# A change to a kernel

A Trainium2 kernel in raw Bass. Each change is traced through the code before it is run; then its result is given, and at the end why.

## The inputs

From the reference program:

~~~python
kernel_name = 'mk_sandwich_d2_jaxref_r8_bc1ee3'
~~~

The reference program's inputs, by name, type and shape:

~~~text
L0_attn_x: float32 [16, 256, 128]
L0_attn_Wq: float32 [128, 128]
L0_attn_Wk1: float32 [128, 128]
L0_attn_Wk2: float32 [128, 128]
L0_attn_Wv: float32 [128, 128]
L0_attn_Wo: float32 [128, 128]
L0_attn_lambda_logit: float32 [16]
L0_ffn_wqkv: float32 [2, 128, 1536]
L0_ffn_q_scale: float32 [2, 64]
L0_ffn_k_scale: float32 [2, 64]
L0_ffn_wo: float32 [2, 512, 128]
L0_ffn_ln_g: float32 [2, 128]
L0_ffn_ln_b: float32 [2, 128]
L0_ffn_w1: float32 [2, 128, 682]
L0_ffn_b1: float32 [2, 682]
L0_ffn_w2: float32 [2, 341, 128]
L0_ffn_b2: float32 [2, 128]
L1_attn_A: float32 [32, 32]
L1_attn_Bm: float32 [32, 32]
L1_attn_C: float32 [128, 32]
L1_attn_D: float32 [128]
L1_attn_W_in: float32 [32, 128]
L1_attn_b_in: float32 [32]
L1_ffn_router_w: float32 [8, 128]
L1_ffn_w_gate: float32 [8, 128, 256]
L1_ffn_w_up: float32 [8, 128, 256]
L1_ffn_w_down: float32 [8, 256, 128]
~~~

## The kernel

This version passes the check below. Parts that the changes do not touch are left out, as marked.

~~~python
import concourse.bass as bass
from concourse import mybir
from contextlib import ExitStack
FP32 = mybir.dt.float32
BF16 = mybir.dt.bfloat16
ALU = mybir.AluOpType
ACT = mybir.ActivationFunctionType
AX = mybir.AxisListType
P = 128
D = 128
BATCH = 16
T = 256
QT = T // P
# ... lines 14 to 21 stand in the diff
    def __init__(self, sem, per, base=0):
        super().__init__(sem, per, base)
# ... lines 24 to 29 stand in the diff
        return self.k
    def wait(self, k):
        self.eng.wait_ge(self.sem, self.at(self.pair, self.half, k))
    def last(self):
# ... lines 34 to 39 stand in the diff
CHAIN_A = 62
CHAIN_B = 10
CHAIN_F = 2
CHAIN_M, CHAIN_M_PRE = 13, 10
def differential_attention(nc, X, consts, weights):
    H, HD = 16, 8
    GH = 4
# ... lines 47 to 50 left out
    with ExitStack() as ctx:
        sb = lambda name, shape, dt=FP32: ctx.enter_context(nc.sbuf_tensor("a_" + name, shape, dt))
        ps = lambda name, shape: ctx.enter_context(nc.psum_tensor("a_" + name, shape, FP32))
        sem = lambda name: nc.alloc_semaphore("a_" + name)
# ... lines 55 to 83 left out
        USES, PRE = 9, 5
        misc_full = Signal(sem("misc_full"), USES, PRE)
        misc_free = Signal(sem("misc_free"), USES, PRE)
# ... lines 87 to 95 left out
        xn_ready = Signal(sem("xn_ready"), 1, 1)
        var_ready = Signal(sem("var_ready"), 2, 1)
        rs_ready = Signal(sem("rs_ready"), 2, 1)
        den_ready = Signal(sem("den_ready"), 1)
        added = Signal(sem("added"), 1)
        zeroed = sem("zeroed")
        own = Chain(sem("own"), CHAIN_A, 4)
        block = ctx.enter_context(nc.Block())
# ... lines 104 to 109 stand in the diff
                pool.memset(tile[:], 1.0 if tile in (Z, ab) else 0.0).then_inc(zeroed, 1)
            def rstd(which, pair, half, k):
                pool.wait_ge(var_ready.sem, var_ready.at(pair, half, k))
                pool.tensor_tensor(rs[:, which, :], mv[:, which, :, 1], minus_half[:, 0:QT], ALU.pow)\
                    .then_inc(rs_ready.sem, 1)
            def mask_heads(half):
                apart(pool, APART["pool"])
                for h in range(H):
# ... lines 118 to 124 stand in the diff
                    rstd(0, pair, half, 1)
                    rstd(1, pair, half, 2)
                    pool.wait_ge(misc_free.sem, misc_free.at(pair, half, P_Q + 1))
                    pool.wait_ge(scored.sem, scored.at(pair, half, 0))
                    mask_heads(half + 1)
            rstd(1, LAST, 0, 1)
        @block.vector
        def _(dve):
# ... lines 133 to 165 left out
            def normalise_x(xs):
# ... lines 167 to 169 left out
                ins.then_inc(xn_ready.sem, 1)
# ... lines 171 to 181 left out
            def normalise_o(pair, half, t):
                dve.wait_ge(misc_full.sem, misc_full.at(pair, half, E_OT0 + t + 1))
                dve.wait_ge(den_ready.sem, den_ready.at(pair, half, 1))
                dve.tensor_tensor(On[:, t, :].rearrange("p (h e) -> p h e", e=HD),
                                  psM[:, :].rearrange("p (h e) -> p h e", e=32)[:, :, 0:HD],
                                  den[:, t, :].unsqueeze(2).broadcast_to([P, H, HD]), ALU.mult)\
                   .then_inc(misc_free.sem, 1)
            def residual(pair, half, k):
                dve.wait_ge(rs_ready.sem, rs_ready.at(pair, half, k))
                for t in range(QT):
                    own.mark(dve.tensor_scalar(yn[:, t, :], y[:, t, :], mv[:, 1, t, 0:1], rs[:, 1, t:t + 1],
                                               ALU.subtract, ALU.mult))
                own.last()
                xs = x_of(pair, half - 1)
                dve.tensor_tensor(xs, xs, yn[:, :, :], ALU.add).then_inc(added.sem, 1)
# ... lines 197 to 207 stand in the diff
                for half in range(2):
                    own.begin(dve, pair, half)
                    for s in range(H):
                        maxima(pair, half + (s + 1) // H, (s + 1) % H)
                        if s == 0:
                            denominators(pair, half)
# ... lines 214 to 218 left out
                        if s == 7:
                            dve.wait_ge(rs_ready.sem, rs_ready.at(pair, half, 1))
                            dve.wait_ge(misc_full.sem, misc_full.at(pair, half - 1, P_XNT + 1))
                            normalise_x(x_of(pair, half + 1))
                        if s == 9:
                            dve.wait_ge(misc_free.sem, misc_free.at(pair, half, E_Y + 1))
# ... lines 225 to 232 left out
            dve.wait_ge(misc_free.sem, misc_free.at(LAST, 0, E_Y + 1))
# ... lines 234 to 236 left out
        def _(act):
# ... lines 238 to 253 left out
            def move_ot(pair, half, g):
                act.wait_ge(pved.sem, pved.at(pair, half, GH * (g + 1)))
                if g == 0:
                    act.wait_ge(misc_full.sem, misc_full.at(pair, half, E_OT1 + 1))
                act.activation(OT[:, g, :], psO[:, :], ACT.Copy).then_inc(otmoved.sem, 1)
            def copy(dst, src, full, scale=1.0):
                act.wait_ge(misc_full.sem, full)
                act.activation(dst, src, ACT.Copy, scale=scale).then_inc(misc_free.sem, 1)
            def prepare(use, p, full):
                if use == P_XNT:
                    copy(xnT[:, :], psM[:, 0:T], full)
                elif use == P_Q:
                    copy(qT[:, :], psM[:, T:512], full, SCALE)
                elif use == P_K1:
                    copy(kT[:, p, 0, :], psM[:, 0:T], full)
                elif use == P_K2:
                    copy(kT[:, p, 1, :], psM[:, T:512], full)
                elif use == P_V:
                    copy(vp[:, p, :, :, 0:HD],
                         psM[:, 0:T].rearrange("p (t h e) -> p t h e", t=QT, e=HD), full)
            act.wait_ge(zeroed, 6)
# ... lines 275 to 281 stand in the diff
                    p = (half + 1) % 2
                    for s in range(H):
                        exps(pair, half + (s + 1) // H, (s + 1) % H)
                        if s == 0:
                            move_ot(pair, half - 1, H // GH - 1)
                        evac_d(pair, half, s)
                        if s in (4, 8, 12):
                            move_ot(pair, half, s // 4 - 1)
                        if s == 6:
                            copy(OnT[:, :], psM[:, 0:T], misc_full.at(pair, half, E_ONT + 1))
                        if s == 8:
                            act.wait_ge(added.sem, added.at(pair, half, 0))
                            copy(y[:, :, :], psM[:, T:512].rearrange("p (t n) -> p t n", t=QT),
                                 misc_full.at(pair, half, E_Y + 1))
                        if 9 <= s <= 13:
# ... lines 297 to 303 left out
                            prepare(use, p, misc_full.at(pair, half, use + 1))
            move_ot(LAST, -1, H // GH - 1)
            copy(OnT[:, :], psM[:, 0:T], misc_full.at(LAST, 0, E_ONT + 1))
            act.wait_ge(added.sem, added.at(LAST, 0, 0))
            copy(y[:, :, :], psM[:, T:512].rearrange("p (t n) -> p t n", t=QT), misc_full.at(LAST, 0, E_Y + 1))
        @block.tensor
        def _(pe):
# ... lines 311 to 338 left out
            def use_misc(use, p, free):
                pe.wait_ge(misc_free.sem, free)
# ... lines 341 to 358 left out
                    ins = pe.matmul(lo, wk1[:, :], xnT[:, :], start=True, stop=True)
                elif use == P_K2:
                    ins = pe.matmul(hi, wk2[:, :], xnT[:, :], start=True, stop=True)
                else:
                    for t in range(QT):
                        ins = pe.matmul(lo[:, t * P:(t + 1) * P], xnT[:, t * P:(t + 1) * P], wv[:, :],
# ... lines 365 to 374 stand in the diff
            with pe.Fori(0, LAST) as pair:
                for half in range(2):
                    for s in range(H):
                        if s == H - 2:
                            pe.wait_ge(misc_free.sem, misc_free.at(pair, half, USES))
                        scores(pair, half + (s + 2) // H, (s + 2) % H)
                        turn(pair, half, s)
                        outputs(pair, half - 1 if s == 0 else half, (s - 1) % H)
                        if s in SCHEDULE:
# ... lines 384 to 386 left out
                            if use == P_XNT:
                                pe.wait_ge(xn_ready.sem, xn_ready.at(pair, half, 1))
                            use_misc(use, half, misc_free.at(pair, half, use))
            outputs(LAST, -1, H - 1)
            pe.wait_ge(otmoved.sem, otmoved.at(LAST, 0, 0))
            for use in (E_OT0, E_OT1, E_ONT, E_Y):
                use_misc(use, 0, misc_free.at(LAST, 0, use))
def normalise_all(nc, name, src, dst, minus_half):
    G = 8
    with ExitStack() as ctx:
        sem = lambda n: nc.alloc_semaphore(name + n)
# ... lines 398 to 400 left out
        stats, var_ready, rs_ready = sem("stats"), sem("var_ready"), sem("rs_ready")
        block = ctx.enter_context(nc.Block())
        @block.gpsimd
        def _(pool):
            with pool.Fori(0, TILES // G) as g:
                pool.wait_ge(var_ready, g + 1)
                pool.tensor_tensor(rs[:, :], mv[:, :, 1], minus_half[:, 0:G], ALU.pow).then_inc(rs_ready, 1)
        @block.vector
        def _(dve):
            with dve.Fori(0, TILES // G) as g:
                tiles = lambda a, t: a[:, bass.ds(g * G + (QT + t), 1), :]
                for t in range(G):
                    ins = dve.bn_stats(st[:, t, :], tiles(src, t)[:, 0, :])
                ins.then_inc(stats, 1)
                dve.wait_ge(stats, g * 2 + 1)
                apart(dve, APART["dve"])
                for t in range(G):
                    ins = dve.bn_aggr(mv[:, t, :], st[:, t, :])
                ins.then_inc(stats, 1)
                dve.wait_ge(stats, g * 2 + 2)
                dve.tensor_scalar(mv[:, :, 1], mv[:, :, 1], EPS_LN, None, ALU.add).then_inc(var_ready, 1)
                dve.wait_ge(rs_ready, g + 1)
                for t in range(G):
                    dve.tensor_scalar(tiles(dst, t)[:, 0, :], tiles(src, t)[:, 0, :], mv[:, t, 0:1], rs[:, t:t + 1],
                                      ALU.subtract, ALU.mult)
def add_normalised(nc, name, X, src, minus_half):
    G = 8
    with ExitStack() as ctx:
        sem = lambda n: nc.alloc_semaphore(name + n)
# ... lines 430 to 433 left out
        stats, var_ready, rs_ready, scaled = sem("stats"), sem("var_ready"), sem("rs_ready"), sem("scaled")
        block = ctx.enter_context(nc.Block())
        @block.gpsimd
        def _(pool):
            with pool.Fori(0, TILES // G) as g:
                pool.wait_ge(var_ready, g + 1)
                pool.tensor_tensor(rs[:, :], mv[:, :, 1], minus_half[:, 0:G], ALU.pow).then_inc(rs_ready, 1)
        @block.vector
        def _(dve):
            with dve.Fori(0, TILES // G) as g:
                for t in range(G):
                    ins = dve.bn_stats(st[:, t, :], src[:, bass.ds(g * G + (QT + t), 1), :][:, 0, :])
                ins.then_inc(stats, 1)
                dve.wait_ge(stats, g * 2 + 1)
                apart(dve, APART["dve"])
                for t in range(G):
                    ins = dve.bn_aggr(mv[:, t, :], st[:, t, :])
                ins.then_inc(stats, 1)
                dve.wait_ge(stats, g * 2 + 2)
                dve.tensor_scalar(mv[:, :, 1], mv[:, :, 1], EPS_LN, None, ALU.add).then_inc(var_ready, 1)
                dve.wait_ge(rs_ready, g + 1)
                for t in range(G):
                    ins = dve.tensor_scalar(yn[:, t, :], src[:, bass.ds(g * G + (QT + t), 1), :][:, 0, :],
                                            mv[:, t, 0:1], rs[:, t:t + 1], ALU.subtract, ALU.mult)
                ins.then_inc(scaled, 1)
                dve.wait_ge(scaled, g + 1)
                xs = X[:, bass.ds(g * G + QT, G), :]
                dve.tensor_tensor(xs, xs, yn[:, :, :], ALU.add)
def window_attention(nc, name, F, consts, w):
# ... lines 463 to 470 left out
    with ExitStack() as ctx:
        sb = lambda n, shape, dt=FP32: ctx.enter_context(nc.sbuf_tensor(name + n, shape, dt))
        ps = lambda n, shape: ctx.enter_context(nc.psum_tensor(name + n, shape, FP32))
        sem = lambda n: nc.alloc_semaphore(name + n)
        staged = sb("staged", [P, QT, D])
# ... lines 476 to 479 left out
        part = sb("part", [P, 2, 2 * W])
# ... lines 481 to 497 left out
        U_HT, U_WO, U_V0, U_V1, U_TQ0, U_TK0, U_TQ1, U_TK1 = range(8)
        USES, PRE = 8, 7
        PEELED = (U_HT, U_V0, U_V1, U_TQ0, U_TK0, U_TQ1, U_TK1)
        misc_full = Signal(sem("misc_full"), USES, PRE)
        misc_free = Signal(sem("misc_free"), USES, PRE)
# ... lines 503 to 508 left out
        qk_ready = Signal(sem("qk_ready"), QT, QT)
# ... lines 510 to 514 left out
        evaced = Signal(sem("evaced"), H, 2)
        pved = Signal(sem("pved"), H, 2)
        otmoved = Signal(sem("otmoved"), NP, 1)
        stage_full = Signal(sem("stage_full"), 1, 1)
        zeroed = sem("zeroed")
        own = Chain(sem("own"), CHAIN_B, 2)
        block = ctx.enter_context(nc.Block())
# ... lines 522 to 527 stand in the diff
                pool.memset(tile[:], 0.0).then_inc(zeroed, 1)
            def norms_and_sum(pair, half, t):
                pool.wait_ge(ss_ready.sem, ss_ready.at(pair, half, t + 1))
                pool.tensor_tensor(rn[:, t, :], ss[:, t, :], minus_half[:, 0:2 * H], ALU.pow).then_inc(rn_ready.sem, 1)
                pool.wait_ge(parts.sem, parts.at(pair, half, t + 1))
                pool.wait_ge(qk_ready.sem, qk_ready.at(pair, half, t))
                pool.tensor_tensor(rot[:, :], part[:, 0, :], part[:, 1, :], ALU.add).then_inc(summed.sem, 1)
            pool.tensor_copy(staged[:, :, :], f_of(0, 0)).then_inc(stage_full.sem, 1)
            for t in range(QT):
                norms_and_sum(0, -1, t)
            with pool.Fori(0, LAST) as pair:
                for half in range(2):
                    pool.wait_ge(misc_full.sem, misc_full.at(pair, half - 1, U_V0 + 1))
                    pool.tensor_copy(staged[:, :, :], f_of(pair, half + 1)).then_inc(stage_full.sem, 1)
                    for t in range(QT):
                        norms_and_sum(pair, half, t)
        @block.vector
        def _(dve):
# ... lines 546 to 560 left out
            def scale(pair, half, t, used):
                dve.wait_ge(summed.sem, summed.at(pair, half, t + 1))
                dve.wait_ge(rn_ready.sem, rn_ready.at(pair, half, t + 1))
                if used is not None:
                    dve.wait_ge(misc_full.sem, used)
                dve.tensor_tensor(qk[:, t, :].rearrange("p (h e) -> p h e", e=HD),
                                  rot[:, :].rearrange("p (h e) -> p h e", e=HD),
                                  rn[:, t, :].unsqueeze(2).broadcast_to([P, 2 * H, HD]), ALU.mult)\
                   .then_inc(qk_ready.sem, 1)
# ... lines 570 to 584 left out
                dve.tensor_scalar(d[:, s, P:384], E[:, s, P:384], rz[:, s, 1:2], None, ALU.mult)\
                   .then_inc(mixed.sem, 1)
            def residual(pair, half, full):
                dve.wait_ge(misc_full.sem, full)
                fs = f_of(pair, half - 1)
                dve.tensor_tensor(fs, psM[:, 0:T].rearrange("p (t n) -> p t n", t=QT), fs, ALU.add)\
                   .then_inc(misc_free.sem, 1)
# ... lines 592 to 603 stand in the diff
                    own.begin(dve, pair, half)
                    for s in range(H):
                        k = inverse(pair, half, s)
                        maxima(pair, half + (s + 1) // H, (s + 1) % H) if s < H - 1 else None
                        normalise(pair, half, s, k)
                        if s == 2:
                            residual(pair, half, misc_full.at(pair, half, U_WO + 1))
# ... lines 611 to 613 left out
                        if s == 4:
                            scale(pair, half, 0, misc_full.at(pair, half - 1, U_TK0 + 1))
                        if s == 6:
                            scale(pair, half, 1, misc_full.at(pair, half - 1, U_TK1 + 1))
# ... lines 618 to 620 left out
            residual(LAST, 0, misc_full.at(LAST, 0, 1))
        @block.scalar
        def _(act):
# ... lines 624 to 635 left out
            def move_ot(pair, half, g):
                act.wait_ge(pved.sem, pved.at(pair, half, GH * (g + 1)))
                if g == 0:
                    act.wait_ge(misc_full.sem, misc_full.at(pair, half, U_WO + 1))
# ... lines 640 to 644 left out
            def use_copy(use, p, full):
                act.wait_ge(misc_full.sem, full)
                if use == U_HT:
                    act.activation(hT[0:64, :], psM[0:64, 0:T], ACT.Copy)
                    ins = act.activation(hT[64:P, 1:T], psM[64:P, 0:T - 1], ACT.Copy)
                elif use in (U_V0, U_V1):
                    ins = act.activation(v[:, p, use - U_V0, :], psM[:, :], ACT.Copy)
                elif use in (U_TQ0, U_TQ1):
                    c = (use - U_TQ0) // 2 * P
                    src = psM[:, :].rearrange("p (n t) -> p n t", t=P)
                    for r in range(2):
                        rows = slice(64 * r, 64 * r + 64)
                        ins = act.activation(qm[rows, p, r::2, c:c + P], src[rows], ACT.Copy)
                else:
                    c = (use - U_TK0) // 2 * P
                    ins = act.activation(kT[:, p, :, c:c + P], psM[:, :].rearrange("p (n t) -> p n t", t=P), ACT.Copy)
                ins.then_inc(misc_free.sem, 1)
# ... lines 662 to 674 stand in the diff
                    p = (half + 1) % 2
                    copy = lambda use: use_copy(use, p, misc_full.at(pair, half, use + 1))
                    for s in range(H):
                        if s < H - 1:
                            exps(pair, half, s + 1)
                        if s == 0:
# ... lines 681 to 687 left out
                        if s == 0:
                            copy(U_HT)
                        if s == 1:
                            square(pair, half, 0)
                        if s == 3:
                            square(pair, half, 1)
                            act.wait_ge(pved.sem, pved.at(pair, half, 0))
                            copy(U_V0)
                        if s == 4:
                            copy(U_V1)
                        if s == 5:
                            act.wait_ge(scored.sem, scored.at(pair, half, 0))
                            copy(U_TQ0)
# ... lines 701 to 705 left out
        def _(pe):
# ... lines 707 to 738 left out
            def use_misc(use, free, fs=None):
                pe.wait_ge(misc_free.sem, free)
                if use == U_HT:
                    for t in range(QT):
                        ins = pe.transpose(psM[:, t * P:(t + 1) * P], fs[:, t, :], ident[:, :])
                elif use == U_WO:
                    for t in range(QT):
                        for n in range(NP):
                            ins = pe.matmul(psM[:, t * P:(t + 1) * P], OT[:, n, t * P:(t + 1) * P], wo[:, n, :],
                                            start=(n == 0), stop=(n == NP - 1))
                elif use in (U_V0, U_V1):
                    t = use - U_V0
                    ins = pe.matmul(psM[:, :], hT[:, t * P:(t + 1) * P], wv[:, :], start=True, stop=True)
                else:
                    t, a = divmod(use - U_TQ0, 2)
                    for n in range(NP):
                        ins = pe.transpose(psM[:, n * P:(n + 1) * P],
# ... lines 756 to 772 stand in the diff
                for half in range(2):
                    use = lambda u, fs=None: use_misc(u, misc_free.at(pair, half, u), fs)
                    for s in range(H):
                        if s == H - 2:
                            pe.wait_ge(qk_ready.sem, qk_ready.at(pair, half, 2))
                            use(U_TQ1)
                            use(U_TK1)
                            pe.wait_ge(misc_free.sem, misc_free.at(pair, half, USES))
# ... lines 781 to 783 left out
                        if s == 0:
                            pe.wait_ge(stage_full.sem, stage_full.at(pair, half, 1))
                            use(U_HT, staged)
# ... lines 787 to 792 left out
                        if s == 3:
                            use(U_V0)
                        if s == 4:
                            use(U_V1)
                        if s == 5:
                            pe.wait_ge(qk_ready.sem, qk_ready.at(pair, half, 1))
                            use(U_TQ0)
# ... lines 800 to 802 left out
            use_misc(U_WO, misc_free.at(LAST, 0, 0))
def feed_forward(nc, name, F, consts, w):
    NT = 4
    N = NT * P
    PAIRS = TILES // NT // 2
# ... lines 808 to 812 left out
    with ExitStack() as ctx:
        sb = lambda n, shape, dt=FP32: ctx.enter_context(nc.sbuf_tensor(name + n, shape, dt))
        ps = lambda n, shape: ctx.enter_context(nc.psum_tensor(name + n, shape, FP32))
        sem = lambda n: nc.alloc_semaphore(name + n)
# ... lines 817 to 820 left out
        xn = sb("xn", [P, NT, D])
        hT = sb("hT", [P, N])
        gg = sb("gg", [P, J, N])
        u = sb("u", [P, J, N])
        fb = sb("fb", [P, NT, D])
        psG = ps("psG", [P, J, N])
        psA = ps("psA", [P, J, N])
        psX = ps("psX", [P, N])
        psY = ps("psY", [P, N])
        shifted = Signal(sem("shifted"), 3 * 16)
        shifted_odd = Signal(sem("shifted_odd"), 3 * 16)
        g_full = Signal(sem("g_full"), J)
        a_full = Signal(sem("a_full"), J)
        gelued = Signal(sem("gelued"), J)
        gated = Signal(sem("gated"), J)
        var_ready = Signal(sem("var_ready"), 1, 1)
        rs_ready = Signal(sem("rs_ready"), 1, 1)
        xn_ready = Signal(sem("xn_ready"), 1, 1)
        x_full = Signal(sem("x_full"), 1, 1)
        h_ready = Signal(sem("h_ready"), 1, 1)
        y_full = Signal(sem("y_full"), 1)
        added = Signal(sem("added"), 1)
        fb_ready = Signal(sem("fb_ready"), 1)
        zeroed = sem("zeroed")
        own = Chain(sem("own"), CHAIN_F, 2)
        block = ctx.enter_context(nc.Block())
        def f_of(pair, half):
            return F[:, bass.ds((pair * 2 + half) * NT + QT, NT), :]
        def z_landed(eng, pair, half):
            signal = (shifted, shifted_odd)[half % 2]
# ... lines 851 to 856 stand in the diff
                sp.dma_start(z[:, p, :, 0:64], fs[:, :, 0:64]).then_inc(done, 16)
                sp.dma_start(z[1:P, p, :, 64:D], fs[0:P - 1, :, 64:D]).then_inc(done, 16)
                sp.dma_start(z[0:1, p, 1::2, 64:D], fs[P - 1:P, 0::2, 64:D]).then_inc(done, 16)
            sp.wait_ge(zeroed, 1)
            shift(0, 0)
            shift(0, 1)
            with sp.Fori(0, PAIRS - 1) as pair:
                for half in range(2):
                    sp.wait_ge(xn_ready.sem, xn_ready.at(pair, half, 0))
                    shift(pair, half + 2)
            sp.wait_ge(xn_ready.sem, xn_ready.at(PAIRS - 1, 0, 0))
            shift(PAIRS - 1, 2)
        @block.gpsimd
        def _(pool):
            pool.memset(z[0:1, :, 0::2, 64:D], 0.0).then_inc(zeroed, 1)
            def rstd(pair, half, k):
                pool.wait_ge(var_ready.sem, var_ready.at(pair, half, k))
                pool.tensor_tensor(rs[:, :], mv[:, :, 1], minus_half[:, 0:NT], ALU.pow).then_inc(rs_ready.sem, 1)
            rstd(0, 0, 0)
            with pool.Fori(0, PAIRS) as pair:
                for half in range(2):
                    rstd(pair, half, 1)
                    pool.wait_ge(added.sem, added.at(pair, half, 0))
                    pool.tensor_tensor(fb[:, :, :], f_of(pair, half), b2[:, :].unsqueeze(1).broadcast_to([P, NT, D]),
                                       ALU.add).then_inc(fb_ready.sem, 1)
        @block.vector
        def _(dve):
# ... lines 884 to 895 left out
            def normalise(pair, half, k):
                dve.wait_ge(rs_ready.sem, rs_ready.at(pair, half, k))
                if k:
                    dve.wait_ge(x_full.sem, x_full.at(pair, half, 0))
                for t in range(NT):
                    ins = dve.tensor_scalar(xn[:, t, :], z[:, (half + k) % 2, t, :], mv[:, t, 0:1], rs[:, t:t + 1],
# ... lines 902 to 910 stand in the diff
                    own.begin(dve, pair, half)
                    variance(pair, half + 1)
                    for j, m in parts:
                        dve.wait_ge(gelued.sem, gelued.at(pair, half, j + 1))
                        dve.wait_ge(a_full.sem, a_full.at(pair, half, j + 1))
                        dve.wait_ge(y_full.sem, y_full.at(pair, half, 0))
# ... lines 917 to 922 left out
                    dve.tensor_tensor(f_of(pair, half), psY[:, :].rearrange("p (t n) -> p t n", t=NT), fb[:, :, :],
                                      ALU.add).then_inc(added.sem, 1)
                    own.end()
        @block.scalar
        def _(act):
            def take_x(full):
# ... lines 929 to 935 stand in the diff
                        act.wait_ge(g_full.sem, g_full.at(pair, half, j + 1))
                        act.wait_ge(gated.sem, gated.at(pair, half, 0))
                        act.activation(gg[0:m, j, :], psG[0:m, j, :], ACT.Gelu, bias=b1[0:m, J + j:J + j + 1])\
                           .then_inc(gelued.sem, 1)
                    take_x(x_full.at(pair, half, 1))
        @block.tensor
        def _(pe):
            def turn_x(full):
                pe.wait_ge(xn_ready.sem, full)
# ... lines 945 to 951 stand in the diff
                    for j, m in parts:
                        pe.wait_ge(gelued.sem, gelued.at(pair, half, 0))
                        pe.matmul(psG[0:m, j, :], w1[:, HID + j * P:HID + j * P + m], hT[:, :], start=True, stop=True)\
                          .then_inc(g_full.sem, 1)
                        pe.wait_ge(gated.sem, gated.at(pair, half, 0))
                        pe.matmul(psA[0:m, j, :], w1[:, j * P:j * P + m], hT[:, :], start=True, stop=True)\
                          .then_inc(a_full.sem, 1)
                    turn_x(xn_ready.at(pair, half, 1))
# ... lines 960 to 966 left out
def state_space(nc, X, F, consts, w):
# ... lines 968 to 973 left out
    with ExitStack() as ctx:
        sb = lambda n, shape, dt=FP32: ctx.enter_context(nc.sbuf_tensor("s_" + n, shape, dt))
        ps = lambda n, shape: ctx.enter_context(nc.psum_tensor("s_" + n, shape, FP32))
        sem = lambda n: nc.alloc_semaphore("s_" + n)
# ... lines 978 to 991 left out
        x_full, xT_ready, u_full, u_ready = (
            sem(n) for n in ("x_full", "xT_ready", "u_full", "u_ready"))
        b_full, h_ready, level_full, p_full, p_ready = (
            sem(n) for n in ("b_full", "h_ready", "level_full", "p_full", "p_ready"))
        y_full, y_ready, var_ready, rs_ready = (sem(n) for n in ("y_full", "y_ready", "var_ready", "rs_ready"))
        own = sem("own")
        block = ctx.enter_context(nc.Block())
# ... lines 999 to 1001 left out
        def _(pool):
            for b in range(BATCH):
                pool.wait_ge(var_ready, b + 1)
                pool.tensor_tensor(rs[:, :], mv[:, :, 1], minus_half[:, 0:QT], ALU.pow).then_inc(rs_ready, 1)
        @block.scalar
        def _(act):
            for b in range(BATCH):
                act.wait_ge(x_full, b + 1)
                if b >= 2:
                    act.wait_ge(u_full, b - 1)
                act.activation(xT[:, b % 2, :], psX[:, b % 2, 0:T], ACT.Copy).then_inc(xT_ready, 1)
            for c in range(2):
                act.wait_ge(u_full, BATCH)
                act.activation(U[:, c * 512:(c + 1) * 512], psU[:, c, :], ACT.Identity, bias=bin_[:, 0:1])\
                   .then_inc(u_ready, 1)
            for l in range(LEVELS - 1):
                act.wait_ge(p_full, l + 1)
                if l >= 1:
                    act.wait_ge(level_full, 2 * l)
                act.activation(pw[:, (l + 1) % 2, :, :], psP[:, 0:T].rearrange("p (a n) -> p a n", a=2), ACT.Copy)\
                   .then_inc(p_ready, 1)
        @block.vector
        def _(dve):
# ... lines 1025 to 1039 left out
            for b in range(BATCH):
# ... lines 1041 to 1054 left out
                dve.wait_ge(rs_ready, b + 1)
# ... lines 1056 to 1064 left out
        def _(pe):
# ... lines 1066 to 1070 left out
            for b in range(BATCH):
# ... lines 1072 to 1075 left out
                ins.then_inc(x_full, 1)
# ... lines 1077 to 1105 left out
def mixture_of_experts(nc, X, F, out, consts, w):
    NT = 4
    N = NT * P
    PAIRS = TILES // NT // 2
# ... lines 1110 to 1113 left out
    with ExitStack() as ctx:
        sb = lambda n, shape, dt=FP32: ctx.enter_context(nc.sbuf_tensor("mx_" + n, shape, dt))
        ps = lambda n, shape: ctx.enter_context(nc.psum_tensor("mx_" + n, shape, FP32))
        sem = lambda n: nc.alloc_semaphore("mx_" + n)
        staged = sb("staged", [P, NT, D])
# ... lines 1119 to 1140 left out
        stage_full = Signal(sem("stage_full"), 1, 1)
        x_full = Signal(sem("x_full"), 1, 1)
# ... lines 1143 to 1154 left out
        rs_ready = Signal(sem("rs_ready"), 1)
        res_ready = Signal(sem("res_ready"), 1)
        stored = [sem("stored_even"), sem("stored_odd")]
        own = Chain(sem("own"), CHAIN_M, CHAIN_M_PRE)
        block = ctx.enter_context(nc.Block())
        def tiles(a, pair, half):
# ... lines 1161 to 1174 stand in the diff
            with pool.Fori(0, PAIRS) as pair:
                for half in range(2):
                    pool.wait_ge(x_full.sem, x_full.at(pair, half, 0))
                    pool.tensor_copy(staged[:, :, :], tiles(F, pair, half + 1)).then_inc(stage_full.sem, 1)
                    pool.wait_ge(var_ready.sem, var_ready.at(pair, half, 1))
                    pool.tensor_tensor(rs[:, :], mv[:, :, 1], minus_half[:, 0:NT], ALU.pow).then_inc(rs_ready.sem, 1)
        @block.scalar
        def _(act):
            def prepare(pair, half):
                act.wait_ge(x_full.sem, x_full.at(pair, half, 0))
                act.activation(hT[:, half % 2, :], psX[:, :], ACT.Copy).then_inc(h_ready.sem, 1)
# ... lines 1186 to 1188 left out
            prepare(0, 0)
            sigmoid_of(0, 0)
            with act.Fori(0, PAIRS) as pair:
                for half in range(2):
                    for e in range(NE):
# ... lines 1194 to 1198 left out
                        if e == 1:
                            prepare(pair, half + 1)
# ... lines 1201 to 1203 left out
        def _(dve):
# ... lines 1205 to 1259 left out
            def finish(pair, half):
# ... lines 1261 to 1267 left out
                own.mark(ins)
                own.last()
                dve.tensor_scalar(mv[:, :, 1], mv[:, :, 1], EPS_LN, None, ALU.add).then_inc(var_ready.sem, 1)
                dve.wait_ge(rs_ready.sem, rs_ready.at(pair, half, 1))
                for t in range(NT):
                    ins = dve.tensor_scalar(yn[:, t, :], Y[:, t, :], mv[:, t, 0:1], rs[:, t:t + 1],
# ... lines 1274 to 1287 stand in the diff
                    own.begin(dve, pair, half)
                    for e in range(NE):
                        for j in range(J):
                            k = e * J + j
                            dve.wait_ge(silued.sem, silued.at(pair, half, k + 1))
                            dve.wait_ge(u_full.sem, u_full.at(pair, half, k + 1))
# ... lines 1294 to 1306 left out
        def _(pe):
            def prepare(pair, half):
                pe.wait_ge(stage_full.sem, stage_full.at(pair, half, 0))
                for t in range(NT):
                    ins = pe.transpose(psX[:, t * P:(t + 1) * P], staged[:, t, :], ident[:, :])
                ins.then_inc(x_full.sem, 1)
# ... lines 1313 to 1326 left out
            prepare(0, 0)
            route(0, 0)
            with pe.Fori(0, PAIRS) as pair:
                for half in range(2):
                    x = hT[:, half % 2, :]
                    for e in range(NE):
# ... lines 1333 to 1341 left out
                        if e == 1:
                            prepare(pair, half + 1)
# ... lines 1344 to 1347 left out
def build(nc, ins, consts_in, out, stop=None):
    with ExitStack() as ctx:
        sb = lambda name, shape, dt=FP32: ctx.enter_context(nc.sbuf_tensor(name, shape, dt))
        sem = lambda name: nc.alloc_semaphore(name)
# ... lines 1352 to 1355 left out
        first.append((X[:, QT:QT + TILES, :], ins["x"].rearrange("b (t p) d -> p (b t) d", p=P)))
        wA = {}
        for k in ("Wq", "Wk1", "Wk2", "Wv", "Wo"):
            wA[k] = sb(k, [P, D])
            first.append((wA[k][:, :], ins[k]))
        consts = {}
        for k, shape, dt, group in (("ident", [P, P], FP32, first), ("identb", [P, P], BF16, first),
# ... lines 1363 to 1365 left out
            group.append((consts[k][:, :], consts_in[k]))
        neglam = consts["neglam"] = sb("neglam", [P, 16])
        first.append((neglam[:, :], ins["lambda_logit"].unsqueeze(0).broadcast_to([P, 16])))
# ... lines 1369 to 1371 left out
        for l in range(2):
# ... lines 1373 to 1383 left out
            wB.append(w)
# ... lines 1385 to 1389 left out
            wF.append(w)
        wS = {}
        for k, shape in (("W_in", [P, 32]), ("b_in", [P, 1]), ("Bm", [P, P]), ("A", [P, P]), ("AT", [P, P]),
                         ("C", [P, D])):
            wS[k] = sb("s_w" + k, shape)
            later.append((wS[k][:, :], ins["s_" + k]))
        wS["D"] = sb("s_wD", [P, D])
        later.append((wS["D"][:, :], row(ins["s_D"])))
# ... lines 1398 to 1403 left out
        with nc.Block() as block:
            @block.sync
            def _(sp):
                for dst, src in first:
                    sp.dma_start(dst, src).then_inc(loaded, 16)
                for dst, src in later:
                    sp.dma_start(dst, src).then_inc(loaded_later, 16)
                sp.wait_ge(loaded, 16 * len(first))
            @block.gpsimd
            def _(pool):
                pool.memset(minus_half[:, :], -0.5)
                pool.memset(APART["dve"], 0.0)
                pool.memset(APART["pool"], 0.0)
                pool.memset(X[:, 0:QT, :], 0.0)
                pool.memset(X[:, QT + TILES:TILES + 2 * QT, :], 0.0)
                pool.memset(F[:, 0:QT, :], 0.0)
                pool.memset(F[:, QT + TILES:, :], 0.0).then_inc(ready, 1)
            @block.scalar
            def _(act):
                act.wait_ge(loaded, 16 * len(first))
                act.activation(neglam[:, :], neglam[:, :], ACT.Exp, scale=-1.0).then_inc(ready, 1)
            @block.vector
            def _(dve):
                dve.wait_ge(ready, 2)
                dve.tensor_scalar(neglam[:, :], neglam[:, :], -1.0, -1.0, ALU.mult, ALU.add).then_inc(ready, 1)
                dve.wait_ge(ready, 3)
                dve.reciprocal(neglam[:, :], neglam[:, :]).then_inc(ready, 1)
        differential_attention(nc, X, consts, wA)
        if stop != "A":
            with nc.Block() as block:
                @block.vector
                def _(dve):
                    dve.wait_ge(loaded_later, 16 * len(later))
                    for w in wB:
                        for tab, s in (("cos", "scale"), ("sin", "scaler")):
                            for t in range(QT):
                                dve.tensor_tensor(w[tab][:, t], w[tab][:, t], w[s][:, :, :], ALU.mult)
# ... lines 1441 to 1459 left out
        stored = nc.alloc_semaphore("stored")
        with nc.Block() as block:
            @block.sync
            def _(sp):
                sp.dma_start(out.rearrange("b (t p) d -> p (b t) d", p=P), X[:, QT:QT + TILES, :]).then_inc(stored, 16)
                sp.wait_ge(stored, 16)
def constants():
# ... lines 1467 to 1480 left out
    half = np.arange(0, 64, 2).astype(f)
# ... lines 1482 to 1484 left out
    base = (half + f(25.6)) / f(89.6)
    scale = base[None] ** ((t - f(128)) / f(32))[:, None]
# ... lines 1487 to 1542 left out
~~~

## The check

Each version is built for the chip and then run in the instruction-level simulator with its race detector on. The run must end, and the outputs must be finite and agree with the reference within bounds. A version can fail by a data race, a semaphore race, a deadlock, NaN or inf, wrong values, a read of memory that it has not written, or a refusal by the build. The simulator fills memory that was never written with NaN and refuses most reads of bytes that still belong to an earlier tile. The race detector takes semaphore waits and drains, with what follows from them, as order. Queue order serves between TensorE's matmuls and transposes, except in the row-tile case below; on another engine it does not order a compute instruction's write after an earlier compute instruction's read, whatever the distance. It also counts as data races, when nothing orders them, two engines on one PSUM bank and 32-partition quadrant, reads included; two matmuls from different row tiles of one tiling mode into one bank and quadrant; and two Pool instructions in which different Q7 cores both read or both write the same 16 partitions, the cores being counted from each operand's start partition. A wait on an engine's compute instruction covers its earlier compute instructions. Most reads of SBUF or PSUM bytes last written under another tensor's name are refused, padding included.

## Change 1, to the kernel above

~~~diff
--- before.py
+++ after.py
@@ -14,8 +14,12 @@
 TILES = BATCH * QT
 EPS_LN = 1e-5
 class Signal:
+    opened = []
     def __init__(self, sem, per, base=0):
-        self.sem, self.per, self.base = sem, per, base
+        self.sem, self.per, self.base = sem, per, base + 1
+        self.opened.append(self)
+    def early(self, k):
+        return k + 1
     def at(self, pair, half, k):
         return pair * (2 * self.per) + (half * self.per + k + self.base)
 class Chain(Signal):
@@ -24,6 +28,8 @@
         self.k = 0
     def begin(self, eng, pair, half):
         self.eng, self.pair, self.half, self.k = eng, pair, half, 0
+    def restart(self, raises):
+        self.base = raises + 1
     def mark(self, ins):
         self.k += 1
         ins.then_inc(self.sem, 1)
@@ -34,6 +40,10 @@
         self.wait(self.k)
     def end(self):
         assert self.k == self.per, f"{self.k} raises a batch, not {self.per}"
+def open_signals(eng):
+    for signal in Signal.opened:
+        eng.sem_inc(signal.sem, 1)
+    Signal.opened.clear()
 APART = {}
 def apart(eng, scratch):
     eng.tensor_tensor(scratch, scratch, scratch, ALU.mult)
@@ -104,6 +114,9 @@
         LAST = BATCH // 2
         def x_of(pair, half):
             return X[:, bass.ds((pair * 2 + (half + 1)) * QT, QT), :]
+        @block.sync
+        def _(sp):
+            open_signals(sp)
         @block.gpsimd
         def _(pool):
             for tile in (vp, OT, Z, ab, dT):
@@ -118,7 +131,7 @@
                     pool.tensor_scalar(qm[:, half % 2, h, :], qT[:, :], headrow[:, h:h + 1], 1.0,
                                        ALU.mult, ALU.mult).then_inc(qm_ready.sem, 1)
             rstd(0, 0, 0, 0)
-            pool.wait_ge(misc_free.sem, 2)
+            pool.wait_ge(misc_free.sem, misc_free.early(2))
             mask_heads(0)
             with pool.Fori(0, LAST) as pair:
                 for half in range(2):
@@ -197,11 +210,11 @@
             dve.memset(psO[:, :], 0.0).then_inc(zeroed, 1)
             dve.wait_ge(zeroed, 6)
             own.begin(dve, 0, 0)
-            own.base = 0
+            own.restart(0)
             variance(0, x_of(0, 0))
-            own.base = own.k
+            own.restart(own.k)
             assert own.k == 4
-            dve.wait_ge(rs_ready.sem, 1)
+            dve.wait_ge(rs_ready.sem, rs_ready.early(1))
             normalise_x(x_of(0, 0))
             maxima(0, 0, 0)
             with dve.Fori(0, LAST) as pair:
@@ -275,7 +288,7 @@
             for signal, n in ((exped, 2), (mixed, 2), (turned, 2), (evaced, 2), (pved, 1)):
                 act.sem_inc(signal.sem, n)
             for n, use in enumerate((P_XNT, P_Q, P_K1, P_K2, P_V)):
-                prepare(use, 0, n + 1)
+                prepare(use, 0, misc_full.early(n + 1))
             exps(0, 0, 0)
             with act.Fori(0, LAST) as pair:
                 for half in range(2):
@@ -365,10 +378,10 @@
                                         start=True, stop=True)
                 ins.then_inc(misc_full.sem, 1)
             pe.wait_ge(zeroed, 6)
-            pe.wait_ge(xn_ready.sem, 1)
+            pe.wait_ge(xn_ready.sem, xn_ready.early(1))
             for n, use in enumerate((P_XNT, P_Q, P_K1, P_K2, P_V)):
-                use_misc(use, 0, n)
-            pe.wait_ge(misc_free.sem, 5)
+                use_misc(use, 0, misc_free.early(n))
+            pe.wait_ge(misc_free.sem, misc_free.early(PRE))
             scores(0, 0, 0)
             scores(0, 0, 1)
             SCHEDULE = {1: E_OT0, 3: E_OT1, 5: E_ONT, 7: E_Y, 8: P_XNT, 9: P_Q, 10: P_K1, 11: P_K2, 12: P_V}
@@ -522,6 +535,9 @@
         LAST = BATCH // 2
         def f_of(pair, half):
             return F[:, bass.ds((pair * 2 + (half + 1)) * QT, QT), :]
+        @block.sync
+        def _(sp):
+            open_signals(sp)
         @block.gpsimd
         def _(pool):
             for tile in (qm, OT, dT, hT, v):
@@ -592,12 +608,12 @@
             dve.memset(psO[:, :], 0.0).then_inc(zeroed, 1)
             dve.wait_ge(zeroed, 6)
             own.begin(dve, 0, 0)
-            own.base = 0
+            own.restart(0)
             for t in range(QT):
                 rotate(0, -1, t)
                 scale(0, -1, t, None)
             assert own.k == 2
-            own.base = own.k
+            own.restart(own.k)
             maxima(0, 0, 0)
             with dve.Fori(0, LAST) as pair:
                 for half in range(2):
@@ -662,13 +678,13 @@
             act.wait_ge(zeroed, 6)
             for signal, n in ((exped, 2), (mixed, 2), (turned, 2), (evaced, 2), (pved, 1)):
                 act.sem_inc(signal.sem, n)
-            use_copy(U_HT, 0, 1)
-            use_copy(U_V0, 0, 2)
+            use_copy(U_HT, 0, misc_full.early(1))
+            use_copy(U_V0, 0, misc_full.early(2))
             square(0, -1, 0)
-            use_copy(U_V1, 0, 3)
+            use_copy(U_V1, 0, misc_full.early(3))
             square(0, -1, 1)
             for n in range(4):
-                use_copy(U_TQ0 + n, 0, 4 + n)
+                use_copy(U_TQ0 + n, 0, misc_full.early(4 + n))
             exps(0, 0, 0)
             with act.Fori(0, LAST) as pair:
                 for half in range(2):
@@ -756,17 +772,17 @@
                                            qk[:, t, a * W + n * P:a * W + (n + 1) * P], ident[:, :])
                 ins.then_inc(misc_full.sem, 1)
             pe.wait_ge(zeroed, 6)
-            pe.wait_ge(stage_full.sem, 1)
-            use_misc(U_HT, 0, staged)
-            pe.wait_ge(misc_free.sem, 1)
+            pe.wait_ge(stage_full.sem, stage_full.early(1))
+            use_misc(U_HT, misc_free.early(0), staged)
+            pe.wait_ge(misc_free.sem, misc_free.early(1))
             project(0, -1, 0)
-            use_misc(U_V0, 1)
+            use_misc(U_V0, misc_free.early(1))
             project(0, -1, 1)
-            use_misc(U_V1, 2)
+            use_misc(U_V1, misc_free.early(2))
             for n in range(4):
-                pe.wait_ge(qk_ready.sem, n // 2 + 1)
-                use_misc(U_TQ0 + n, 3 + n)
-            pe.wait_ge(misc_free.sem, PRE)
+                pe.wait_ge(qk_ready.sem, qk_ready.early(n // 2 + 1))
+                use_misc(U_TQ0 + n, misc_free.early(3 + n))
+            pe.wait_ge(misc_free.sem, misc_free.early(PRE))
             scores(0, 0, 0)
             scores(0, 0, 1)
             with pe.Fori(0, LAST) as pair:
@@ -851,6 +867,7 @@
             eng.wait_ge(signal.sem, (pair + half // 2) * 48 + 48)
         @block.sync
         def _(sp):
+            open_signals(sp)
             def shift(pair, half):
                 done = (shifted, shifted_odd)[half % 2].sem
                 p, fs = half % 2, f_of(pair, half)
@@ -902,9 +919,9 @@
                                             ALU.subtract, ALU.mult)
                 ins.then_inc(xn_ready.sem, 1)
             own.begin(dve, 0, 0)
-            own.base = 0
+            own.restart(0)
             variance(0, 0)
-            own.base = own.k
+            own.restart(own.k)
             normalise(0, 0, 0)
             with dve.Fori(0, PAIRS) as pair:
                 for half in range(2):
@@ -929,7 +946,7 @@
                 act.wait_ge(x_full.sem, full)
                 act.activation(hT[:, :], psX[:, :], ACT.Identity, scale=lg[:, 0:1], bias=lb[:, 0:1])\
                    .then_inc(h_ready.sem, 1)
-            take_x(1)
+            take_x(x_full.early(1))
             with act.Fori(0, PAIRS) as pair:
                 for half in range(2):
                     for j, m in parts:
@@ -945,7 +962,7 @@
                 for t in range(NT):
                     ins = pe.transpose(psX[:, t * P:(t + 1) * P], xn[:, t, :], ident[:, :])
                 ins.then_inc(x_full.sem, 1)
-            turn_x(1)
+            turn_x(xn_ready.early(1))
             with pe.Fori(0, PAIRS) as pair:
                 for half in range(2):
                     pe.wait_ge(h_ready.sem, h_ready.at(pair, half, 0))
@@ -1161,14 +1178,17 @@
             return a[:, bass.ds((pair * 2 + half) * NT + QT, NT), :]
         @block.sync
         def _(sp):
+            open_signals(sp)
             o = out.rearrange("b (t p) d -> p (b t) d", p=P)
+            for s in stored:
+                sp.sem_inc(s, 1)
             with sp.Fori(0, PAIRS) as pair:
                 for half in range(2):
                     sp.wait_ge(res_ready.sem, res_ready.at(pair, half, 1))
                     sp.dma_start(o[:, bass.ds((pair * 2 + half) * NT, NT), :], res[:, half, :, :])\
                       .then_inc(stored[half], 16)
             for s in stored:
-                sp.wait_ge(s, 16 * PAIRS)
+                sp.wait_ge(s, 16 * PAIRS + 1)
         @block.gpsimd
         def _(pool):
             pool.tensor_copy(staged[:, :, :], tiles(F, 0, 0)).then_inc(stage_full.sem, 1)
@@ -1274,14 +1294,14 @@
                                             ALU.subtract, ALU.mult)
                 own.mark(ins)
                 own.last()
-                dve.wait_ge(stored[half % 2], pair * 16)
+                dve.wait_ge(stored[half % 2], pair * 16 + 1)
                 dve.tensor_tensor(res[:, half % 2, :, :], yn[:, :, :], tiles(X, pair, half), ALU.add)\
                    .then_inc(res_ready.sem, 1)
             own.begin(dve, 0, 0)
-            own.base = 0
+            own.restart(0)
             choose(0, 0)
             gates(0, 0)
-            own.base = own.k
+            own.restart(own.k)
             assert own.k == CHAIN_M_PRE, own.k
             with dve.Fori(0, PAIRS) as pair:
                 for half in range(2):
~~~

### Trace

1. Hunks in diff order.
- `Signal` gains the class list `opened`. `base` becomes `base + 1`, and `early(k)` returns `k + 1`.
- `Chain` gains `restart(raises)`, which sets `base = raises + 1`.
- `open_signals(eng)` raises every listed semaphore by 1 and clears the list.
- Attention A: a new sync body calls `open_signals(sp)`. The constant waits on `misc_free`, `rs_ready`, `misc_full` and `xn_ready` become `early`, and `own` uses `restart`.
- Window attention: the same, with `stage_full`, `qk_ready`, `misc_full` and `misc_free`.
- Feed-forward: `open_signals(sp)` goes at the head of the sync body. `take_x`, `turn_x` and `own` move. The wait on `shifted` stays as context.
- Mixture: `open_signals(sp)` is added, and both `stored` semaphores are raised by 1. Their waits become `pair * 16 + 1` and `16 * PAIRS + 1`.
- No buffer, bank, shape or data index changes.

2. Are the numbers consistent? In A, `var_ready = Signal(..., 2, 1)` has base 2. `rstd(0, 0, 0, 0)` waits for 2, which is one SP raise and one DVE raise. At pair 1, half 0, k = 1 the wait is 4+0+1+2 = 7, against 6 before. At pair 7, half 1 it is 28+2+1+2 = 33, against 32. Every `at` moves by exactly one and every listed semaphore gains exactly one.

3. Does `own` follow? `Chain.__init__` passes through `Signal.__init__`, so `own` is listed. `restart(0)` gives base 1, so the first mark waits for 2. After four marks `restart(4)` gives base 5, and pair 0's first mark waits for 6: 1 + 4 + 1. `CHAIN_B` restarts to 3 after two marks, and the mixture restarts to 11 after ten. The asserts read `own.k`, which is unchanged.

4. Is each signal opened once, and by its own block? The visible constructors stand before `nc.Block()` in each function, and the sync bodies run after them. `Signal.opened.clear()` empties the list, so a second layer does not raise the first layer's semaphores. `state_space` and the two normalise functions use bare semaphores and need nothing.

5. Does any constant wait on a Signal remain unmoved? The A and B preambles are converted: in A, PE `early(0)` to `early(4)` and then `early(PRE)`; ACT `early(1)` upward. In B the passing calls `use_misc(U_V0, 1)` and `use_misc(U_TQ0 + n, 3 + n)` match `early(1)` and `early(3 + n)`. `residual(LAST, 0, misc_full.at(...))` uses `at`. `zeroed` is no Signal. One visible wait does remain: `eng.wait_ge(signal.sem, (pair + half // 2) * 48 + 48)` on `shifted` and `shifted_odd`, both Signals and both raised by 1.

6. Does that unmoved wait let DVE read `z` early? SP raises 1, and three DMAs raise 16 each. With two DMAs done the count is 33, below 48; with three it is 49. For the next even batch the threshold is 96: five DMAs give 81 and six give 97. At the granularity of a whole DMA, all are still required, and the missing one cannot be replaced by the SP raise. The next shift into a `z` half follows `xn_ready`, so its DMAs cannot fill in.

7. That argument has a limit. The Trainium skill's DMA page says the semaphore climbs by one as each of the engines lands. On the chip 1 + 47 = 48 therefore opens the wait with one engine's share missing. This is a real weakness there. In the check it fails only if a DMA's 16 is modelled as separate raises. The printed lines do not say so, and the raw form `.then_inc(done, 16)` is one increment.

8. Can an opening raise be swapped for a producer's later raise? A wait for k+1 always implies at least k producer raises, so data cannot be read early. The remaining question is whether the detector sees two different sets of raises meeting one wait.

9. A: DVE marks `own` and waits, with `own` last in the visible list. Its first wait therefore needs SP's final raise, and later DVE work follows all openings. `xn_ready` then carries that to PE, PE's `misc_full` carries it to ACT, and `var_ready` carries it to Pool before `mask_heads`. The sixteen `qm_ready` raises thus follow the opening raise. ACT's early `sem_inc(signal.sem, n)` runs unordered with SP's raise. The first waits on `exped`, `mixed`, `turned` and `evaced`, for 2, come when their engines already follow both raises; later waits on those signals need the sum of both, as with `zeroed`.

10. B: PE's first Signal wait is `stage_full.early(1)`. It needs SP's raise as well as Pool's, because Pool's second raise waits for `misc_full`. `stage_full` is opened after all the signals listed before it, so PE and then ACT follow those openings. `own` comes later, but DVE has one mark when it needs two raises, so its chain also takes the SP raise.

11. Feed-forward: `turn_x(xn_ready.early(1))` sits behind DVE's `own` chain, so PE, ACT and Pool are all ordered behind the openings. SP itself opens before it waits on `zeroed` and issues `shift`, so no cycle arises. `gelued.at(0, 0, 0)` is 1, met by the opening. `added.at(0, 0, 0)` is 1, likewise.

12. Mixture: `stage_full` is first in the list, so PE's first wait orders only that one opening. Could ACT's first gate wait be met by two PE raises without SP? The PE loop's own waits and the signal order are left out, so this cannot be decided from the printed lines. A PE wait on a later-listed signal would bring the opening with it.

13. `stored[half]`: the wait for 1 at pair 0 can be met only by SP's raise, because the DMA follows `res_ready`, which follows that wait. At pair 1, 17 needs the raise and one DMA. At the end, 16 * PAIRS + 1 needs all of them. The skill's table asks for a DMA semaphore of 0 at first use and waits at multiples of 16. These lines depart from that rule, which leaves a risk of refusal or of a complaint; the arithmetic itself is sound.

14. Deadlock: SP's openings wait on nothing, so every shifted threshold is reachable. No wait exceeds its total.

15. Weighing. No certain fault is found. The riskiest access is DVE's read of `z` behind the unmoved `* 48 + 48`, closed at whole-DMA counts by 1 + 32 = 33 < 48. Second is the unordered opening raise in the mixture, whose kind would be a semaphore race. Third is the non-multiple count on DMA semaphores. The forecast is a pass, with real doubt on the semaphore side.

Verdict before the run: it passes the check (chance of passing: 64 in 100).

### Result

The version failed with a semaphore race.

~~~text
SemaphoreRace: DVE (I-4089) waits for semaphore $144 f0shifted >= 48, which can be met part-way through SP (I-3945) (incremented it to 1), SP (I-3961) (incremented it to 17), SP (I-3962) (incremented it to 33), SP (I-3963) (incremented it to 49): on hardware the wait may pass before all of it has landed.
~~~

## Trying a fix

Step 7 found this weakness, left by the unmoved line of step 5. In the message SP (I-3945) is the opening raise to 1, and I-3961 to I-3963 are the three 16-count DMAs ending at 49. DVE (I-4089) still asks for 48, one short of full landing.

~~~diff
--- before.py
+++ after.py
@@ -865,5 +865,5 @@
         def z_landed(eng, pair, half):
             signal = (shifted, shifted_odd)[half % 2]
-            eng.wait_ge(signal.sem, (pair + half // 2) * 48 + 48)
+            eng.wait_ge(signal.sem, (pair + half // 2) * 48 + 49)
         @block.sync
         def _(sp):
~~~

The wait becomes 49, then 97 and onward: one opening raise plus 48 for each shift, so no DMA share can be missing. The same line serves shifted, shifted_odd and both feed-forward layers. The totals reach each threshold, so no deadlock follows. The stored waits already carry their extra one. The remaining risk is a mixture signal whose opening raise is unordered with its producer, in left-out lines that this fault may have hidden. Chance of passing: 80 in 100.

The patched version passed the check.

The run confirms that a threshold of 49, then 97 and onward, closes the race. It also shows no second fault behind it: the forecast's mixture risk, a guess at left-out lines, did not appear. This cures the fault and gives up no part of the change. Leaving both shift semaphores out of `Signal.opened` would be another place to mend; those two would then not get the opening raise. The patched version was not run on a chip.

## Why change 1 failed

The Trainium skill's DMA page gives the deciding rule: a DMA's 16 is up to sixteen separate +1 writes, one per engine, and only the full count means that all data has landed. In the passing kernel the same literal wait was sound because nothing added a stray 1 to the count.

A chip could give wrong values: by that page, DVE may read part of `z` stale (not run).

The trace in hindsight. Step 7 found the exact fault, "1 + 47 = 48", with the right rule, then set it aside by supposing that the check might count a DMA's 16 as a single raise because `.then_inc(done, 16)` is one increment in the code. That was assumed, not shown, and the check lists a semaphore race among its failures. Step 6's whole-DMA arithmetic (33 below 48, 81 below 96) is correct but at the wrong granularity, and step 15 closed the risk on it.

Step 13 shows the contrast that should have settled it: `pair * 16 + 1` and `16 * PAIRS + 1` move with the added 1, so those waits still need all sixteen raises of each DMA they count. Its remark that they depart from the table's rule pointed at no fault of this kind: the patched version keeps those lines and passes.

Step 2's "Every `at` moves by exactly one" holds, but `z_landed` calls no `at`. Step 8's conclusion "so data cannot be read early" holds only for waits that moved: the unmoved 48 implies just 47 raises from the DMAs, where 48 are needed.

To carry over. When a change adds an offset to semaphores, check every literal wait on them, and for a DMA semaphore count in single raises: the threshold must equal the offset plus the full multiple of 16, since a lower one can pass with part of the last DMA outstanding.
